# A change to a kernel

A Trainium2 kernel in raw Bass. Each change is traced through the code before it is run; then its result is given, and at the end why.

## The inputs

The reference program's inputs, by name, type and shape:

~~~text
x: float32 [128, 64, 128]
ctx_1024: float32 [128, 64, 128]
_lenS2: int32 [128]
mask_BxS_bf1: bool [128, 64]
L0_attn_WQ: float32 [128, 128]
L0_attn_bQ: float32 [128]
L0_attn_WK: float32 [128, 128]
L0_attn_bK: float32 [128]
L0_attn_WV: float32 [128, 128]
L0_attn_bV: float32 [128]
L0_attn_WO: float32 [8, 128]
L0_attn_bO: float32 [128]
L0_xattn_Wq: float32 [128, 128]
L0_xattn_bq: float32 [128]
L0_xattn_Wk: float32 [128, 128]
L0_xattn_bk: float32 [128]
L0_xattn_Wv: float32 [128, 128]
L0_xattn_bv: float32 [128]
L0_xattn_Wo: float32 [128, 128]
L0_xattn_bo: float32 [128]
L0_ffn_w1: float32 [512, 128]
L0_ffn_conv_w: float32 [512, 1, 3]
L0_ffn_conv_b: float32 [512]
L0_ffn_w2: float32 [128, 512]
L1_attn_Wq: float32 [128, 128]
L1_attn_bq: float32 [128]
L1_attn_Wk: float32 [128, 128]
L1_attn_bk: float32 [128]
L1_attn_Wv: float32 [128, 128]
L1_attn_bv: float32 [128]
L1_attn_Wo: float32 [128, 128]
L1_attn_bo: float32 [128]
L1_attn_gamma: float32 [128]
L1_attn_beta: float32 [128]
L1_xattn_Wq: float32 [128, 128]
L1_xattn_bq: float32 [128]
L1_xattn_Wk: float32 [128, 128]
L1_xattn_bk: float32 [128]
L1_xattn_Wv: float32 [128, 128]
L1_xattn_bv: float32 [128]
L1_xattn_Wf: float32 [128, 128]
L1_xattn_bf: float32 [128]
L1_ffn_router_w: float32 [8, 128]
L1_ffn_gate_proj: float32 [8, 128, 352]
L1_ffn_up_proj: float32 [8, 128, 352]
L1_ffn_down_proj: float32 [8, 352, 128]
L2_attn_ln1_w: float32 [4, 128]
L2_attn_tm_mix_k: float32 [4, 1, 1, 128]
L2_attn_tm_mix_v: float32 [4, 1, 1, 128]
L2_attn_tm_mix_r: float32 [4, 1, 1, 128]
L2_attn_tm_k_w: float32 [4, 128, 128]
L2_attn_tm_v_w: float32 [4, 128, 128]
L2_attn_tm_r_w: float32 [4, 128, 128]
L2_attn_tm_o_w: float32 [4, 128, 128]
L2_attn_time_decay: float32 [4, 128]
L2_attn_time_first: float32 [4, 128]
L2_attn_ln2_w: float32 [4, 128]
L2_attn_cm_mix_k: float32 [4, 1, 1, 128]
L2_attn_cm_mix_r: float32 [4, 1, 1, 128]
L2_attn_cm_k_w: float32 [4, 512, 128]
L2_attn_cm_v_w: float32 [4, 128, 512]
L2_attn_cm_r_w: float32 [4, 128, 128]
L2_attn_lnf_w: float32 [128]
L2_xattn_W: float32 [128, 128]
L2_xattn_b: float32 [128]
L2_ffn_Wg: float32 [128, 8]
L2_ffn_bg: float32 [8]
L2_ffn_W1: float32 [8, 128, 512]
L2_ffn_b1: float32 [8, 512]
L2_ffn_W2: float32 [8, 512, 128]
L2_ffn_b2: float32 [8, 128]
L3_attn_Wq: float32 [128, 128]
L3_attn_bq: float32 [128]
L3_attn_Wk: float32 [128, 128]
L3_attn_bk: float32 [128]
L3_attn_Wv: float32 [128, 128]
L3_attn_bv: float32 [128]
L3_attn_rel_emb: float32 [16, 511]
L3_xattn_Wq1: float32 [128, 512]
L3_xattn_Wk1: float32 [128, 512]
L3_xattn_Wv1: float32 [128, 512]
L3_xattn_Wk2: float32 [128, 512]
L3_xattn_Wv2: float32 [128, 512]
L3_xattn_Wo: float32 [512, 128]
L3_xattn_bo: float32 [128]
L3_ffn_slot_query: float32 [1, 16, 128]
L3_ffn_d_Wq: float32 [128, 128]
L3_ffn_d_Wk: float32 [128, 128]
L3_ffn_d_Wv: float32 [128, 128]
L3_ffn_d_Wo: float32 [128, 128]
L3_ffn_d_bq: float32 [128]
L3_ffn_d_bk: float32 [128]
L3_ffn_d_bv: float32 [128]
L3_ffn_d_bo: float32 [128]
L3_ffn_c_Wq: float32 [128, 128]
L3_ffn_c_Wk: float32 [128, 128]
L3_ffn_c_Wv: float32 [128, 128]
L3_ffn_c_Wo: float32 [128, 128]
L3_ffn_c_bq: float32 [128]
L3_ffn_c_bk: float32 [128]
L3_ffn_c_bv: float32 [128]
L3_ffn_c_bo: float32 [128]
L3_ffn_e_ln_g: float32 [16, 128]
L3_ffn_e_ln_b: float32 [16, 128]
L3_ffn_e_W1: float32 [16, 128, 512]
L3_ffn_e_b1: float32 [16, 512]
L3_ffn_e_Wg: float32 [16, 128, 512]
L3_ffn_e_bg: float32 [16, 512]
L3_ffn_e_W2: float32 [16, 512, 128]
L3_ffn_e_b2: float32 [16, 128]
~~~

## The kernel

This version passes the check below. Parts that the changes do not touch are left out, as marked.

~~~python
from contextlib import ExitStack
import numpy as np
import concourse.bass as bass
from concourse import mybir
F32 = mybir.dt.float32
U8 = mybir.dt.uint8
I32 = mybir.dt.int32
ALU = mybir.AluOpType
ACT = mybir.ActivationFunctionType
AX = mybir.AxisListType.X
P = 128
B, S = 128, 64
# ... lines 13 to 24 left out
    def sb(self, name, shape, dt=F32):
        return self.ctx.enter_context(self.nc.sbuf_tensor(f"{self.name}_{name}", shape, dt))
# ... lines 27 to 31 left out
    def sem(self, name):
        self.semaphores.append(self.nc.alloc_semaphore(f"{self.name}_{name}"))
        return self.semaphores[-1]
# ... lines 35 to 48 left out
    def __init__(self, s, name, width, k, mean, var, eps, after=None):
        self.width, self.k, self.mean, self.var = width, k, mean, var
        self.eps = k["eps5"] if eps == 1e-5 else k["eps6"]
# ... lines 52 to 95 left out
    for _, _, step, at in sorted(steps, key=lambda s: s[:2]):
# ... lines 97 to 109 left out
def interleaved(*groups):
    order = sorted((start + (m - first) * period + place, g, j, m) for g, (first, turns, start, period, steps) in enumerate(groups)
                   for j, (place, _) in enumerate(steps) for m in range(first, first + turns))
    for _, g, j, m in order:
        groups[g][4][j][1](m)
# ... lines 115 to 142 left out
def mha(nc, k, name, cross, w, col, scale, at, out_mult=1.0, has_wo=True, add_q=False, bias=None,
        rowmask=None, centred=True, arriving=None, early=None, ahead=(), in_place=False):
    CT = 256
    NB, NT = CT // S, T // CT
    with ExitStack() as ctx:
# ... lines 148 to 151 left out
        bias_sb = s.sb("bias", [P, 16 * S]) if bias is not None else None
# ... lines 153 to 162 left out
        ps = ctx.enter_context(nc.psum_tensor(f"{name}_ps", [P, 8, BANK], F32))
# ... lines 164 to 175 left out
        PERIOD, place = at
# ... lines 177 to 205 left out
        def log_then_exp(act, dst, from_psum, first, second, t, power, eps=None):
# ... lines 207 to 517 left out
def wide_mha(nc, k, name, cross, w, col, scale, at, out_mult=1.0, has_wo=True, add_q=False, bias=None,
        rowmask=None, centred=True, arriving=None, early=None, ahead=(), by_dve=()):
    CT = 256
    NB, NT = CT // S, T // CT
    with ExitStack() as ctx:
# ... lines 523 to 526 left out
        bias_sb = s.sb("bias", [P, 16 * S]) if bias is not None else None
# ... lines 528 to 537 left out
        ps = ctx.enter_context(nc.psum_tensor(f"{name}_ps", [P, 8, BANK], F32))
# ... lines 539 to 551 left out
        PERIOD, place = at
# ... lines 553 to 572 left out
        def log_then_exp(act, dst, from_psum, first, second, t, power, eps=None):
# ... lines 574 to 578 left out
            act.activation(dst, dst, ACT.Exp, scale=power).then_inc(second, 1)
        @block.sync
        def _(sp):
            if early is None:
                for tile, part in zip(W, w):
                    sp.dma_start(tile[:], part).then_inc(loaded, 16)
# ... lines 585 to 639 left out
        def _(pe):
# ... lines 641 to 716 left out
            def variance(t):
                pe.wait_ge(sq_ready, t + 1)
                pe.matmul(ps[:, 7, CT:2 * CT], k["avg"][:], sq[t % 2][:], start=True, stop=True).then_inc(var_mm, 1)
# ... lines 720 to 746 left out
        def _(act):
# ... lines 748 to 761 left out
            def exponentials(half):
                def step(t):
                    e = E[t % 2][:, 16 * half:16 * half + 16, :]
                    act.wait_ge(sub_ready[half], t + 1)
                    act.activation(e, e, ACT.Exp).then_inc(exp_ready[half], 1)
# ... lines 767 to 772 left out
            def square(t):
# ... lines 774 to 778 left out
                if centred:
                    act.activation(sq[t % 2][:], r[t % 2][:], ACT.Square).then_inc(sq_ready, 1)
                else:
                    act.activation(sq[t % 2][:], ps[:, 7, 0:CT], ACT.Square, bias=bo[:]).then_inc(sq_ready, 1)
# ... lines 783 to 793 left out
        def _(dve):
            dve.tensor_scalar(bk[:], column("bk"), scale, None, ALU.mult).then_inc(bk_ready, 1)
# ... lines 796 to 871 left out
def quantised_ffn(nc, k, early):
    CT, NS, HT = 512, 4, 4
    NT, CLOSE_AFTER = T // CT, 5
    with ExitStack() as ctx:
# ... lines 876 to 886 left out
        ps = ctx.enter_context(nc.psum_tensor("L0_ffn_ps", [P, 8, BANK], F32))
# ... lines 888 to 927 left out
        def _(pe):
            def turn_tokens(t):
# ... lines 930 to 934 left out
                if t == 0:
                    pe.wait_ge(w_abs, 2)
                    pe.matmul(ps[:, 0, 0:2], k["avg"][:], wsum[:], start=True, stop=True).then_inc(w_total, 1)
# ... lines 938 to 995 left out
            def widen(t):
                pe.wait_ge(rs_ready, t // 4 + 1)
                pe.wait_ge(var_ready, min(t + CLOSE_AFTER, NT - 1) + 1)
                if t >= 1:
                    pe.wait_ge(closed, t)
                for j in range(NS):
                    c0 = NS * t + j
                    m = pe.matmul(ps[:, 7, j * P:(j + 1) * P], rs[:, c0:c0 + 1].to_broadcast([P, P]), ident[:],
                                  start=True, stop=True)
                m.then_inc(wide_mm, 1)
# ... lines 1006 to 1010 left out
        def _(act):
# ... lines 1012 to 1018 left out
            def quantise_tokens(t):
# ... lines 1020 to 1023 left out
                for j in range(NS):
                    m = act.activation(xq[u][:, j, :], ps[:, 6, j * P:(j + 1) * P], ACT.Identity, bias=half_round[:],
                                       scale=qs[u][:, 0, j:j + 1])
# ... lines 1027 to 1040 left out
            def silu(half):
                def step(t):
                    part = c[t % 2][:, 2 * half:2 * half + 2, :]
                    act.wait_ge(c_ready[half], t + 1)
                    act.activation(part, part, ACT.Silu).then_inc(silu_ready[half], 1)
# ... lines 1046 to 1066 left out
            def square(t):
# ... lines 1068 to 1070 left out
                act.activation(sq[t % 2][:], x_of(t), ACT.Square).then_inc(sq_ready, 1)
            def rstd(t):
                if t % 4 < 3:
                    return
                part = slice(NS * (t - 3), NS * (t + 1))
                act.wait_ge(var_ready, t + 1)
                act.preload_act_table_set("natural_log_exp_and_others")
                act.activation(rs[:, part], var[:, part], ACT.Ln, bias=k["eps5"]).then_inc(ln_ready, 1)
                act.wait_ge(ln_ready, t // 4 + 1)
                act.activation(rs[:, part], rs[:, part], ACT.Exp, scale=-0.5).then_inc(rs_ready, 1)
# ... lines 1081 to 1086 left out
        def _(dve):
            dve.memset(half_round[:], ROUND).then_inc(round_set, 1)
            def token_scales(u, j, part, src, sem, t):
                dve.tensor_reduce(amax[u][:, j, part], src, AX, ALU.max, apply_absolute_value=True).then_inc(sem, 1)
# ... lines 1091 to 1094 left out
                dve.reciprocal(qs[u][:, j, part], qinv[u][:, j, part]).then_inc(sem, 1)
# ... lines 1096 to 1173 left out
def linear_attention(nc, k, early, col):
    CT, NS = 512, 4
    NB, NT = CT // S, T // CT
    with ExitStack() as ctx:
# ... lines 1178 to 1183 left out
        kv, at = s.sbs("kv", [P, 2, NS, P]), s.sbs("at", [P, CT])
        ra, sa, h, rb, sb = (s.sbs(n, [P, CT]) for n in ("ra", "sa", "h", "rb", "sb"))
        ps = ctx.enter_context(nc.psum_tensor("L1_attn_ps", [P, 8, BANK], F32))
# ... lines 1187 to 1208 left out
        def _(pe):
# ... lines 1210 to 1265 left out
            def variance_a(t):
# ... lines 1267 to 1269 left out
                pe.matmul(ps[:, 7, :], k["avg"][:], sa[t % 2][:], start=True, stop=True).then_inc(va_mm, 1)
# ... lines 1271 to 1274 left out
            def variance_b(t):
                pe.wait_ge(sqb_ready, t + 1)
                pe.wait_ge(lna_ready, t + 1)
                pe.matmul(ps[:, 7, :], k["avg"][:], sb[t % 2][:], start=True, stop=True).then_inc(vb_mm, 1)
# ... lines 1279 to 1282 left out
        def _(act):
            act.preload_act_table_set("natural_log_exp_and_others")
            def exp_keys(t):
                u = t % 2
                act.wait_ge(k_low, t + 1)
                act.activation(low_k[u][:], low_k[u][:], ACT.Exp).then_inc(k_exp, 1)
            def exp_queries(t):
                u = t % 2
                act.wait_ge(q_low, t + 1)
                act.activation(low_q[u][:], low_q[u][:], ACT.Exp).then_inc(q_exp, 1)
            def square_keys(t):
# ... lines 1294 to 1296 left out
                act.activation(ks[t % 2][:], fk[t % 2][:], ACT.Square).then_inc(k_sq, 1)
            def key_scale(t):
                act.wait_ge(ks_mm, t + 1)
                act.activation(ks[t % 2][:], ps[:, 3, :], ACT.Ln, bias=k["eps6"]).then_inc(ks_ln, 1)
                act.wait_ge(ks_ln, t + 1)
                act.activation(ks[t % 2][:], ks[t % 2][:], ACT.Exp, scale=-0.5).then_inc(ks_ready, 1)
# ... lines 1303 to 1312 left out
            def square_a(t):
# ... lines 1314 to 1316 left out
                act.activation(sa[t % 2][:], ra[t % 2][:], ACT.Square).then_inc(sqa_ready, 1)
            def rstd_a(t):
                act.wait_ge(va_mm, t + 1)
                act.activation(sa[t % 2][:], ps[:, 7, :], ACT.Ln, bias=k["eps6"]).then_inc(lna_ready, 1)
                act.wait_ge(lna_ready, t + 1)
                act.activation(sa[t % 2][:], sa[t % 2][:], ACT.Exp, scale=-0.5).then_inc(rsa_ready, 1)
            def square_b(t):
# ... lines 1324 to 1326 left out
                act.activation(sb[t % 2][:], rb[t % 2][:], ACT.Square).then_inc(sqb_ready, 1)
            def rstd_b(t):
                act.wait_ge(vb_mm, t + 1)
                act.activation(sb[t % 2][:], ps[:, 7, :], ACT.Ln, bias=k["eps5"]).then_inc(lnb_ready, 1)
                act.wait_ge(lnb_ready, t + 1)
                act.activation(sb[t % 2][:], sb[t % 2][:], ACT.Exp, scale=-0.5).then_inc(rsb_ready, 1)
# ... lines 1333 to 1404 left out
def routed_experts(nc, k, d, name, early, ahead=()):
    gated = name == "L1_ffn"
    NE, NT, RING = 8, T // P, 8
    SLOTS = 2 * NT + NE
    TURNS = SLOTS // RING
    F = d[name + "_up"].shape[2]
    FT = -(-F // P)
    rows = [min(P, F - P * a) for a in range(FT)]
    UP = 2 * F if gated else F
    CT, NQ, QT = 4 * P, T // (4 * P), 4
    xrows = nc.dram_tensor(name + "_xrows", (T, P), F32, kind="Internal").ap()
    yrows = nc.dram_tensor(name + "_yrows", ((2 * NT + SLOTS) * P, P), F32, kind="Internal").ap()
    with ExitStack() as ctx:
        s = Scope(nc, ctx, name)
        wide = s.sb("wide", [P, P + NE])
# ... lines 1420 to 1424 left out
        iota, ticket, before, total_of, resets, dump, rank = (
            k[x] for x in ("iota", "ticket", "before", "ones", "resets", "dump", "rank"))
        lg, pr, hot1, hot2, eq, both, slot, upto = (s.sb(x, [P, NE, NT]) for x in (
            "lg", "pr", "hot1", "hot2", "eq", "both", "slot", "upto"))
        small = s.sb("small", [P, 6, NT])
# ... lines 1430 to 1449 left out
        ps = s.psum("ps")
# ... lines 1451 to 1470 left out
        def _(sp):
# ... lines 1472 to 1484 left out
            for v in range(RING):
                sp.wait_ge(scattered[v], 16 * TURNS)
# ... lines 1487 to 1511 left out
        def _(pe):
            pe.wait_ge(wide_ready, 1)
            for g, js in enumerate(parts3):
                if g >= 4:
                    pe.wait_ge(tok_ready, g - 3)
                for a, j in enumerate(js):
                    r = pe.matmul(ps[0][:, g % 4, a * (P + NE):(a + 1) * (P + NE)], xres[:, j * P:(j + 1) * P], wide[:],
# ... lines 1519 to 1533 left out
            def tokens(t):
                pe.wait_ge(gathered[t % RING], 16 * (t // RING + 1))
                pe.wait_ge(xT_ready, t + 1)
                pe.transpose(ps[0][:, 3, 0:P], xg[t % RING][:], ident[:]).then_inc(x_mm, 1)
# ... lines 1538 to 1564 left out
            staggered(SLOTS, 1, (0, tokens), (1.1, expand), (2.75, turn), (4.4, contract))
# ... lines 1566 to 1574 left out
            def variance(q):
# ... lines 1576 to 1578 left out
                pe.matmul(ps[q // 2 % 2][:, 2 + q % 2, :], k["avg"][:], sq[q % 3], start=True, stop=True) \
# ... lines 1580 to 1582 left out
        def _(act):
# ... lines 1584 to 1595 left out
            def centre(first, last):
                for n in range(first, last):
# ... lines 1598 to 1601 left out
                    act.activation(mT[0][0:height, 0:P], block, ACT.Copy, scale=-1.0 / P, accum_out=mean[0:height, j:j + 1]) \
# ... lines 1603 to 1607 left out
            act.activation(pr[:], lg[:], ACT.Exp).then_inc(exp_ready, 1)
            act.wait_ge(second_ready, 1)
            act.activation(small[:, 3:5, :], small[:, 3:5, :], ACT.Exp).then_inc(exp_ready, 1)
            act.wait_ge(hi_ready, 2)
            for g in range(GROUPS):
                if g >= 2:
                    act.wait_ge(col_ready, g - 1)
                for n in range(3):
                    j = 8 * g + 5 + n
                    act.activation(apart[:, 3 * (g % 2) + n, :], iota[:], ACT.Square, bias=neg_hi[:, j:j + 1]).then_inc(apart_ready, 1)
                if g >= 3:
                    act.wait_ge(inv_mm, g - 2)
                for n in range(3):
                    j = 8 * g + 5 + n
                    act.wait_ge(apart_ready, 3 * g + n + 1)
                    h = act.activation(col_hot[g % 3][:, 5 + n, :], apart[:, 3 * (g % 2) + n, :], ACT.Relu,
                                       bias=ticket[:, j:j + 1], scale=neg_ticket[:, j:j + 1])
# ... lines 1625 to 1649 left out
            def weigh(q):
                v = q % 4
                act.wait_ge(y_loaded[v], 32 * (q // 4 + 1))
                for a in range(2):
                    j = 4 * q + a
                    z = act.activation(ya[v][:, a, :], ya[v][:, a, :], ACT.Identity, scale=wt[:, 0, j:j + 1])
                z.then_inc(weighed, 1)
            def square(q):
                act.wait_ge(xc_mm, q + 1)
                act.activation(sq[q % 3], ps[q // 2 % 2][:, q % 2, :], ACT.Square).then_inc(sq_ready, 1)
            def rstd(q):
# ... lines 1661 to 1663 left out
                act.activation(rs[q % 3], ps[q // 2 % 2][:, 2 + q % 2, :], ACT.Ln, bias=k["eps5"]).then_inc(ln_ready, 1)
                act.wait_ge(ln_ready, q + 1)
                act.activation(rs[q % 3], rs[q % 3], ACT.Exp, scale=-0.5).then_inc(rs_ready, 1)
            staggered(NQ, 2.7, (0, weigh), (3.3, square), (6.4, rstd))
        @block.vector
        def _(dve):
            dve.sem_inc(xT_ready, 1)
            dve.sem_inc(y_ready, 1)
            dve.tensor_copy(wide[:, P:P + NE], k[name + "_router"][:])
            dve.tensor_copy(wide[:, 0:P], ident[:]).then_inc(wide_ready, 1)
# ... lines 1674 to 1687 left out
            def first_of(marked, hot):
                then(dve.tensor_reduce(small[:, 5, :], over_experts(marked), AX, ALU.max))
                dve.tensor_tensor(hot[:], rank3, by_token(small[:, 5, :]), ALU.is_equal).then_inc(hot_ready, 1)
            then(dve.memset(small[:, 3, :], 0.0))
# ... lines 1692 to 1702 left out
            then(dve.tensor_reduce(small[:, 0, :], over_experts(lg), AX, ALU.max))
            dve.tensor_tensor(lg[:], lg[:], by_token(small[:, 0, :]), ALU.subtract).then_inc(shifted, 1)
# ... lines 1705 to 1709 left out
            dve.tensor_reduce(small[:, 4, :], over_experts(slot), AX, ALU.max).then_inc(route, 1)
            steps[0] += 1
            dve.wait_ge(route, steps[0])
            then(dve.tensor_tensor(eq[:], slot[:], by_token(small[:, 4, :]), ALU.is_equal))
# ... lines 1714 to 1768 left out
            then(dve.tensor_reduce(small[:, 1, :], over_experts(pr), AX, ALU.add))
            then(dve.reciprocal(small[:, 2, :], small[:, 1, :]))
            then(dve.tensor_tensor(wt[:], small[:, 3:5, :], small[:, 2:3, :].to_broadcast([P, 2, NT]), ALU.mult))
            if gated:
                then(dve.tensor_tensor(small[:, 3, :], wt[:, 0, :], wt[:, 1, :], ALU.add))
                then(dve.reciprocal(small[:, 4, :], small[:, 3, :]))
                then(dve.tensor_tensor(wt[:], wt[:], small[:, 4:5, :].to_broadcast([P, 2, NT]), ALU.mult))
# ... lines 1776 to 1824 left out
def rwkv(nc, k, d, ahead=()):
    NL, CT = 4, 512
    NT, NB, S1, FT = T // CT, CT // S, S + 1, 4
    TURNS, PERIOD = NL * NT, 17.9
    END, END_PERIOD = TURNS * PERIOD + -1.0, 7.184657726639579
    LOW, GAP, RANGE = -1e38, 40.0, -40.0
    with ExitStack() as ctx:
        s = Scope(nc, ctx, "L2_attn", flights=1)
        xw = s.sb("xw", [P, T])
        now, old = s.sb("now", [P, NL * 3, P]), s.sb("old", [P, NL * 3, P])
        rnow = s.sb("rnow", [P, NL, P])
        wo, wck, wcv = s.sb("wo", [P, NL, P]), s.sb("wck", [P, NL, FT * P]), s.sb("wcv", [P, NL, FT, P])
        col = s.sb("col", [P, NL, 9])
        tnow, told, cnow, cold = (s.sb("tnow", [P, NL, 3]), s.sb("told", [P, NL, 3]), s.sb("cnow", [P, NL, 2]),
                                  s.sb("cold", [P, NL, 2]))
# ... lines 1840 to 1845 stand in the diff
        gv, dn, er, er2, mix, rmix, rmix2 = (s.sb(x, [P, CT]) for x in ("gv", "dn", "er", "er2", "mix", "rmix", "rmix2"))
        kmix, = (s.sb(x, [P, CT]) for x in ("kmix",))
        rl = s.sb("rl", [P, FT, CT])
        ps = s.psum("ps")[0]
        col_loaded, w_steps, rate_exp, ready = (s.sem(x) for x in ("col_loaded", "w_steps", "rate_exp", "ready"))
        w_loaded = [s.sem(f"w_loaded{l}") for l in range(NL)]
        sq1, var1_mm, ln1, rs1, h1, k_mm, v_mm, r_mm, rc, er_exp, er_ready, mx = (s.sem(x) for x in (
            "sq1", "var1_mm", "ln1", "rs1", "h1", "k_mm", "v_mm", "r_mm", "rc", "er_exp", "er_ready", "mx"))
        ab_arg, ab_ready, g_raw, g_arg, g_ready, bv_ready, den_ready, num_ready, gv_ready, top, low, low_r = (
            s.sem(x) for x in ("ab_arg", "ab_ready", "g_raw", "g_arg", "g_ready", "bv_ready", "den_ready", "num_ready",
                               "gv_ready", "top", "low", "low_r"))
        ln_low, rec, wkv, o_mm, xc2, sq2, var2_mm, ln2, rs2, h2, half_mix, mixed = (s.sem(x) for x in (
            "ln_low", "rec", "wkv", "o_mm", "xc2", "sq2", "var2_mm", "ln2", "rs2", "h2", "half_mix", "mixed"))
        half_kmix, kmixed = (s.sem(x) for x in ("half_kmix", "kmixed"))
        half_rmix, rmixed, half_rmix2, rmixed2 = (s.sem(x) for x in ("half_rmix", "rmixed", "half_rmix2", "rmixed2"))
# ... lines 1861 to 1866 stand in the diff
        LOADS = 6
        def at(m):
# ... lines 1869 to 1875 left out
        def tokens(t):
            return t.rearrange("p b t -> p (b t)")
        @block.sync
        def _(sp):
# ... lines 1880 to 1882 left out
            for l in range(NL):
# ... lines 1884 to 1886 left out
                    sp.dma_start(tile[:, l, :], wkvro[l, :, j, :]).then_inc(w_loaded[l], 16)
                sp.dma_start(wck[:, l, :], d["L2_attn_wck"][l]).then_inc(w_loaded[l], 16)
# ... lines 1889 to 1901 stand in the diff
            def keys(m):
                pe.wait_ge(kmixed, m + 1)
# ... lines 1904 to 1906 left out
                if m:
                    pe.wait_ge(ab_arg, m)
                    pe.wait_ge(g_raw, m)
                pe.matmul(ps[:, 2, :], now[:, 3 * at(m)[0], :], kmix[:], start=True, stop=True).then_inc(k_mm, 1)
            def values(m):
                pe.wait_ge(h1, m + 1)
# ... lines 1913 to 1916 left out
            def receptance(m):
                pe.wait_ge(rmixed, m + 1)
                if m:
                    pe.wait_ge(rc, m)
                pe.matmul(ps[:, 4, :], now[:, 3 * at(m)[0] + 2, :], rmix[:], start=True, stop=True).then_inc(r_mm, 1)
# ... lines 1922 to 1939 stand in the diff
            def receptance2(m):
                l = at(m)[0]
# ... lines 1942 to 1945 left out
            def contract(m, half):
                pe.wait_ge((sra, srb)[half], m + 1)
                if not half:
                    pe.wait_ge(rrc, m + 1)
                for a in (2 * half, 2 * half + 1):
                    r = pe.matmul(ps[:, 7, :], wcv[:, at(m)[0], a, :], rl[:, a, :], start=(a == 0), stop=(a == FT - 1))
# ... lines 1952 to 1955 left out
            def end_sum(m):
                e = m - TURNS
                bank = 2 + e % 2
                pe.wait_ge(h1, m + 1)
                if e == 0:
                    pe.wait_ge(ab_arg, TURNS)
                    pe.wait_ge(g_raw, TURNS)
                elif e == 1:
                    pe.wait_ge(bv_ready, TURNS)
                    pe.wait_ge(gv_ready, TURNS)
                else:
                    pe.wait_ge(eclosed, e - 1)
                pe.matmul(ps[:, bank, :], center[:], xres[:, e * CT:(e + 1) * CT], start=True, stop=False)
                pe.matmul(ps[:, bank, :], endw[:], hp1[:, :, 1:S1], start=False, stop=True).then_inc(er_mm, 1)
            def end_variance2(m):
                e = m - TURNS
                pe.wait_ge(esq2, e + 1)
                if e:
# ... lines 1974 to 1980 stand in the diff
                            (60.2, lambda m: hidden(m, 1)), (63.6, lambda m: contract(m, 0)),
                            (65.1, lambda m: contract(m, 1)), (70.0, centred))),
                        (TURNS, NT, END, END_PERIOD, ((-1.7, variance1), (11.9, end_sum), (14.7, end_variance2))))
        @block.scalar
        def _(act):
            act.preload_act_table_set("natural_log_exp_and_others")
            act.wait_ge(col_loaded, 32)
            act.activation(rate[:], col[:, :, 4], ACT.Exp).then_inc(rate_exp, 1)
            def square1(m):
                if m >= NT:
                    act.wait_ge(xc3, m - NT + 1)
                if m:
                    act.wait_ge(var1_mm, m)
                act.activation(sqa[:], before(m), ACT.Square).then_inc(sq1, 1)
# ... lines 1995 to 2004 stand in the diff
                if m % NT == 0:
                    act.wait_ge(ready, m // NT + 1)
                if m:
                    act.wait_ge(r_mm, m)
                act.activation(flat(rmix[:]), hp1[:, :, 1:S1], ACT.Identity, scale=tnow[:, l, 2:3]).then_inc(half_rmix, 1)
            def half_mixed_k(m):
                l = at(m)[0]
                act.wait_ge(h1, m + 1)
# ... lines 2013 to 2016 left out
                act.activation(flat(kmix[:]), hp1[:, :, 1:S1], ACT.Identity, scale=tnow[:, l, 0:1]).then_inc(half_kmix, 1)
            def exp_r(m):
                act.wait_ge(rc, m + 1)
                act.activation(er[:], er[:], ACT.Exp, scale=-1.0).then_inc(er_exp, 1)
            def ln_r(m):
                act.wait_ge(er_exp, m + 1)
                act.activation(er[:], er[:], ACT.Ln, bias=1.0).then_inc(er_ready, 1)
            def exp_ab(m):
                act.wait_ge(ab_arg, m + 1)
                e2 = ex[:, 1:3, :, :].rearrange("p j b t -> p (j b) t")[:, :, 1:S]
                act.activation(e2, e2, ACT.Exp).then_inc(ab_ready, 1)
            def exp_g(m):
                act.wait_ge(g_arg, m + 1)
                act.activation(ex[:, 0, :, 1:S], ex[:, 0, :, 1:S], ACT.Exp).then_inc(g_ready, 1)
            def ln_denominator(m):
# ... lines 2032 to 2034 left out
                act.activation(tokens(dl[:]), dn[:], ACT.Ln).then_inc(ln_low, 1)
            def reciprocal(m):
                act.wait_ge(low_r, m + 1)
                act.activation(tokens(dl[:]), tokens(dl[:]), ACT.Exp, scale=-1.0).then_inc(rec, 1)
            def square2(m):
                act.wait_ge(xc2, m + 1)
                if m:
                    act.wait_ge(var2_mm, m)
                act.activation(sqb[:], xw[:, at(m)[1]], ACT.Square).then_inc(sq2, 1)
# ... lines 2044 to 2053 stand in the diff
                if m:
                    act.wait_ge(kkb_mm, m)
                act.activation(flat(mix[:]), hp2[:, :, 1:S1], ACT.Identity, scale=cnow[:, l, 0:1]).then_inc(half_mix, 1)
            def half_mixed_r2(m):
                l = at(m)[0]
                act.wait_ge(h2, m + 1)
                if m:
                    act.wait_ge(rr_mm, m)
                act.activation(flat(rmix2[:]), hp2[:, :, 1:S1], ACT.Identity, scale=cnow[:, l, 1:2]).then_inc(half_rmix2, 1)
            def rectified(m, half):
                act.wait_ge((kka_mm, kkb_mm)[half], m + 1)
# ... lines 2065 to 2073 stand in the diff
            def ln_rr(m):
                act.wait_ge(er2_exp, m + 1)
                act.activation(er2[:], er2[:], ACT.Ln, bias=1.0).then_inc(er2_ln, 1)
            def sigmoid_rr(m):
                act.wait_ge(er2_ln, m + 1)
                act.activation(er2[:], er2[:], ACT.Exp, scale=-1.0).then_inc(er2_ready, 1)
            def end_square2(m):
                e = m - TURNS
                act.wait_ge(er_mm, e + 1)
                if e:
                    act.wait_ge(evar2, e)
                else:
                    act.wait_ge(r_mm, TURNS)
                act.activation(rmix[:], ps[:, 2 + e % 2, :], ACT.Square).then_inc(esq2, 1)
            def end_rstd2(m):
# ... lines 2089 to 2105 stand in the diff
        @block.gpsimd
        def _(pool):
            def denominator(m):
# ... lines 2109 to 2113 left out
            def denominator_r(m):
                pool.wait_ge(ln_low, m + 1)
                pool.wait_ge(er_ready, m + 1)
                pool.tensor_tensor(tokens(dl[:]), er[:], tokens(dl[:]), ALU.add).then_inc(low_r, 1)
            def quotient(m):
                pool.wait_ge(rec, m + 1)
# ... lines 2120 to 2126 stand in the diff
                pool.tensor_tensor(hp2[:, :, 1:S1], flat(xw[:, at(m)[1]]), flat(rsb[:]), ALU.mult).then_inc(h2, 1)
            def numerator(m):
                pool.wait_ge(gv_ready, m + 1)
# ... lines 2130 to 2132 left out
            staggered(TURNS, PERIOD, (28.1, numerator), (19.2, denominator), (30.1, denominator_r), (34.9, quotient), (39.3, normal2))
        @block.vector
        def _(dve):
# ... lines 2136 to 2160 left out
            def prepare(l):
# ... lines 2162 to 2164 left out
                then(dve.tensor_reduce(wo_mean[:, l:l + 1], wo[:, l, :], AX, ALU.add))
                then(dve.tensor_scalar(wo_mean[:, l:l + 1], wo_mean[:, l:l + 1], 1.0 / P, None, ALU.mult))
                then(dve.tensor_scalar(wo[:, l, :], wo[:, l, :], wo_mean[:, l:l + 1], None, ALU.subtract))
# ... lines 2168 to 2174 stand in the diff
                    dve.wait_ge(kmixed, m)
                    dve.wait_ge(v_mm, m)
                    dve.wait_ge(rmixed, m)
                dve.tensor_tensor(hp1[:, :, 1:S1], flat(before(m)), flat(rsa[:]), ALU.mult).then_inc(h1, 1)
            def mix_r(m):
                l = at(m)[0]
                dve.wait_ge(half_rmix, m + 1)
                dve.scalar_tensor_tensor(flat(rmix[:]), hp1[:, :, 0:S], told[:, l, 2:3], flat(rmix[:]), ALU.mult, ALU.add) \
# ... lines 2183 to 2193 left out
            def running_max(m):
                dve.wait_ge(k_mm, m + 1)
                if m:
                    dve.wait_ge(ab_arg, m)
                    dve.wait_ge(g_raw, m)
                dve.tensor_tensor_scan(tokens(mm[:]), tokens(decay[:, at(m)[0], :, :]), ps[:, 2, :], LOW, ALU.add, ALU.max) \
                    .then_inc(mx, 1)
            def exponents_ab(m):
# ... lines 2202 to 2206 left out
                dve.scalar_tensor_tensor(ex[:, 1, :, 1:S], mm[:, :, 0:S - 1], rate[:, l:l + 1], mm[:, :, 1:S], ALU.add, ALU.subtract)
                dve.tensor_tensor(ex[:, 2, :, 1:S], flat(ps[:, 2, :])[:, :, 1:S], mm[:, :, 1:S], ALU.subtract).then_inc(ab_arg, 1)
            def exponent_g(m):
# ... lines 2210 to 2214 left out
                dve.scalar_tensor_tensor(ex[:, 0, :, 1:S], flat(ps[:, 2, :])[:, :, 1:S], col[:, l, 5:6], mm[:, :, 0:S - 1],
                                         ALU.add, ALU.subtract).then_inc(g_raw, 1)
            def clamp_g(m):
                dve.wait_ge(g_raw, m + 1)
# ... lines 2219 to 2225 left out
            def scan_den(m):
# ... lines 2227 to 2229 left out
                dve.tensor_tensor_scan(tokens(den[:]), tokens(ex[:, 1, :, :]), tokens(ex[:, 2, :, :]), 0.0, ALU.mult, ALU.add) \
                    .then_inc(den_ready, 1)
            def scan_num(m):
# ... lines 2233 to 2235 left out
                dve.tensor_tensor_scan(tokens(num[:]), tokens(ex[:, 1, :, :]), tokens(bv[:]), 0.0, ALU.mult, ALU.add) \
                    .then_inc(num_ready, 1)
            def bonus(m):
# ... lines 2239 to 2243 left out
            def residual1(m):
                dve.wait_ge(o_mm, m + 1)
                dve.tensor_tensor(xw[:, at(m)[1]], before(m), ps[:, 1, :], ALU.add).then_inc(xc2, 1)
            def mix_k(m):
# ... lines 2248 to 2250 left out
                    .then_inc(mixed, 1)
            def mix_r2(m):
                l = at(m)[0]
# ... lines 2254 to 2262 stand in the diff
                    dve.wait_ge(z_mm, m)
                dve.tensor_scalar(er2[:], ps[:, 7, :], -40.0, None, ALU.max).then_inc(rrc, 1)
            def gated(m):
                dve.wait_ge(er2_ready, m + 1)
                dve.wait_ge(vv_mm, 2 * m + 2)
                dve.tensor_tensor(er2[:], er2[:], ps[:, 7, :], ALU.mult).then_inc(z, 1)
            def residual2(m):
                dve.wait_ge(z_mm, m + 1)
# ... lines 2271 to 2283 stand in the diff
                        (TURNS, NT, END, END_PERIOD, ((10.2, normal1), (25.1, end_close))))
def padded_attention(nc, k, d, col, early, ahead):
    CT = 512
    NB, NP, NT, RING = CT // S, CT // P, T // CT, 4
    SCALE = float(P) ** -0.5
    with ExitStack() as ctx:
# ... lines 2290 to 2297 left out
        at, sq, rs = s.sbs("at", [P, CT]), s.sbs("sq", [P, CT]), s.sbs("rs", [P, CT])
        ps = ctx.enter_context(nc.psum_tensor("L2_xattn_ps", [P, 8, BANK], F32))
# ... lines 2300 to 2310 left out
        tokens = d["ctx_tokens"]
# ... lines 2312 to 2314 left out
        def _(sp):
            for stage in ahead:
                stage.load(sp)
            for t in range(NT):
                if t >= RING:
                    sp.wait_ge(o_mm, t - RING + 1)
                for j in range(2):
                    for half in range(2):
                        b = t * NB + 4 * j + 2 * half
                        sp.dma_start(ct[t % RING][64 * half:64 * half + 64, j, :, :],
                                     tokens[b:b + 2].rearrange("b k f -> k b f")).then_inc(ct_loaded[t % RING], 16)
# ... lines 2326 to 2334 left out
        def _(pe):
# ... lines 2336 to 2374 left out
            def variance(t):
# ... lines 2376 to 2378 left out
                pe.matmul(ps[:, 6, :], k["avg"][:], sq[t % 2][:], start=True, stop=True).then_inc(var_mm, 1)
# ... lines 2380 to 2382 left out
        def _(act):
            act.preload_act_table_set("natural_log_exp_and_others")
            def exponentials(t):
                act.wait_ge(sub_ready, t + 1)
                act.activation(E[t % 2][:], E[t % 2][:], ACT.Exp, scale=SCALE).then_inc(exp_ready, 1)
# ... lines 2388 to 2400 left out
            def square(t):
# ... lines 2402 to 2404 left out
                act.activation(sq[t % 2][:], x_of(t), ACT.Square).then_inc(sq_ready, 1)
            def rstd(t):
# ... lines 2407 to 2409 left out
                act.activation(rs[t % 2][:], ps[:, 6, :], ACT.Ln, bias=k["eps5"]).then_inc(ln_ready, 1)
                act.wait_ge(ln_ready, t + 1)
                act.activation(rs[t % 2][:], rs[t % 2][:], ACT.Exp, scale=-0.5).then_inc(rs_ready, 1)
# ... lines 2413 to 2415 left out
        def _(dve):
# ... lines 2417 to 2429 left out
            def by_pair(part):
                return part.rearrange("p (a o) -> p a o", o=1).to_broadcast([P, NP, S])
# ... lines 2432 to 2475 left out
def joint_attention(nc, k, early, col):
    CT, NB, HP, DJ = 256, 4, 4, 64
    INNER = 2 * HP * DJ
    NT = T // CT
    with ExitStack() as ctx:
# ... lines 2481 to 2489 left out
        ps = ctx.enter_context(nc.psum_tensor("L3_xattn_ps", [P, 8, BANK], F32))
# ... lines 2491 to 2536 left out
        def _(pe):
# ... lines 2538 to 2556 left out
            def scores(j):
                def step(t):
# ... lines 2559 to 2564 left out
                    for hp in range(HP):
                        for h2 in range(2):
                            for b2 in range(2):
                                b = 2 * j + b2
                                m = pe.matmul(to[64 * b2:64 * b2 + 64, h2, hp * P:(hp + 1) * P],
                                              Qt[u][64 * h2:64 * h2 + 64, hp, b * S:(b + 1) * S],
                                              Kt[u][64 * h2:64 * h2 + 64, hp, :, b * S:(b + 1) * S],
# ... lines 2572 to 2625 left out
        def _(act):
            act.preload_act_table_set("natural_log_exp_and_others")
            def copy_keys(name, src, mm, ready):
                def step(t):
                    act.wait_ge(mm, t + 1)
# ... lines 2631 to 2641 left out
            def exponent(j):
                def step(t):
                    act.wait_ge(sub_ready[j], t + 1)
                    act.activation(E[t % 2][:, j], E[t % 2][:, j], ACT.Exp).then_inc(exp_ready[j], 1)
# ... lines 2646 to 2657 left out
            def square(t):
# ... lines 2659 to 2661 left out
                act.activation(sq[t % 2][:], r[t % 2][:], ACT.Square).then_inc(sq_ready, 1)
            def log_var(t):
# ... lines 2664 to 2666 left out
                act.activation(rs[t % 2][:], ps[:, 6 + t % 2, CT:2 * CT], ACT.Ln, bias=k["eps5"]).then_inc(ln_ready, 1)
            def rstd(t):
                act.wait_ge(ln_ready, t + 1)
                act.activation(rs[t % 2][:], rs[t % 2][:], ACT.Exp, scale=-0.5).then_inc(rs_ready, 1)
# ... lines 2671 to 2747 left out
def slot_experts(nc, k, d, col, out, stored):
    CT, NP, NS, NE, FT = 512, 4, 16, 16, 4
    NB, NT, HELD = CT // S, T // CT, 8
# ... lines 2751 to 2774 left out
def slot_gather(nc, k, d, cc, x_of, slots, load_expert, ecol, ecol_loaded):
    CT, NP, NS = 512, 4, 16
    NB, NT, HELD = CT // S, T // CT, 8
# ... lines 2778 to 2790 left out
        D, half = s.sbs("D", [P, NB, 8, NS]), s.sbs("half", [P, NB, 4, NS])
        ps = ctx.enter_context(nc.psum_tensor("L3_gather_ps", [P, 8, BANK], F32))
# ... lines 2793 to 2956 left out
def slot_mlps(nc, k, slots, load_expert, w, w_loaded, ecol, ecol_loaded, ahead):
    NS, NE, FT, HELD, NQ = 16, 16, 4, 8, 4
    w1, wg, w2 = w
    with ExitStack() as ctx:
# ... lines 2961 to 2964 left out
        ps = ctx.enter_context(nc.psum_tensor("L3_mlps_ps", [P, 8, BANK], F32))
# ... lines 2966 to 2979 left out
        def _(pe):
            for q in range(NQ):
                pe.matmul(ps[:, q, :], k["center"][:], flat[:, q * BANK:(q + 1) * BANK], start=True, stop=True).then_inc(xc_mm, 1)
            for q in range(NQ):
                pe.wait_ge(sq_ready, q + 1)
                pe.matmul(ps[:, 4 + q, :], k["avg"][:], rs[q][:], start=True, stop=True).then_inc(var_mm, 1)
# ... lines 2986 to 3007 left out
        def _(act):
            act.preload_act_table_set("natural_log_exp_and_others")
            for q in range(NQ):
                act.wait_ge(xc_mm, q + 1)
                act.activation(rs[q][:], ps[:, q, :], ACT.Square).then_inc(sq_ready, 1)
            for q in range(NQ):
                act.wait_ge(var_mm, q + 1)
                act.activation(rs[q][:], ps[:, 4 + q, :], ACT.Ln, bias=k["eps5"]).then_inc(ln_ready, 1)
            for q in range(NQ):
                act.wait_ge(ln_ready, q + 1)
                act.activation(rs[q][:], rs[q][:], ACT.Exp, scale=-0.5).then_inc(rs_ready, 1)
# ... lines 3019 to 3031 left out
        def _(dve):
# ... lines 3033 to 3036 left out
            def scale(e):
# ... lines 3038 to 3054 left out
def slot_combine(nc, k, early, cc, x_of, slots, out, stored):
    CT, NP, NS = 512, 4, 16
    NB, NT = CT // S, T // CT
    SCALE = DH ** -0.5
    ident = k["ident"]
    with ExitStack() as ctx:
# ... lines 3061 to 3069 left out
        at, sq, rs = s.sbs("at", [P, CT]), s.sbs("sq", [P, CT]), s.sbs("rs", [P, CT])
        ps = ctx.enter_context(nc.psum_tensor("L3_combine_ps", [P, 8, BANK], F32))
# ... lines 3072 to 3088 left out
        def _(pool):
# ... lines 3090 to 3092 left out
            def own_heads(to, tile, t):
                part = tile[:, :, t * NB:(t + 1) * NB].rearrange("p s (b o) -> p b o s", o=1).to_broadcast([P, NB, 8, NS])
# ... lines 3095 to 3111 left out
        def _(pe):
# ... lines 3113 to 3175 left out
            def variance(t):
                pe.wait_ge(sq_ready, t + 1)
                pe.matmul(ps[:, 7, :], k["avg"][:], sq[t % 2][:], start=True, stop=True).then_inc(var_mm, 1)
# ... lines 3179 to 3182 left out
        def _(act):
# ... lines 3184 to 3187 left out
            def copy_queries(t):
# ... lines 3189 to 3191 left out
                act.activation(Qt[t % 2][:], ps[:, 5, :], ACT.Identity, bias=b_in[:], scale=SCALE).then_inc(q_ready, 1)
# ... lines 3193 to 3200 left out
            def exponentials(t):
                act.wait_ge(sub_ready, t + 1)
                act.activation(E[t % 2][:], E[t % 2][:], ACT.Exp).then_inc(exp_ready, 1)
# ... lines 3204 to 3209 left out
            def square(t):
# ... lines 3211 to 3213 left out
                act.activation(sq[t % 2][:], x_of(t), ACT.Square).then_inc(sq_ready, 1)
            def rstd(t):
# ... lines 3216 to 3218 left out
                act.activation(rs[t % 2][:], ps[:, 7, :], ACT.Ln, bias=k["eps5"]).then_inc(ln_ready, 1)
                act.wait_ge(ln_ready, t + 1)
                act.activation(rs[t % 2][:], rs[t % 2][:], ACT.Exp, scale=-0.5).then_inc(rs_ready, 1)
# ... lines 3222 to 3443 left out
~~~

## The check

Each version is built for the chip and then run in the instruction-level simulator with its race detector on. The run must end, and the outputs must be finite and agree with the reference within bounds. A version can fail by a data race, a semaphore race, a deadlock, NaN or inf, wrong values, a read of memory that it has not written, or a refusal by the build. The simulator fills memory that was never written with NaN and refuses most reads of bytes that still belong to an earlier tile.

## Change 1, to the kernel above

~~~diff
--- before.py
+++ after.py
@@ -1840,6 +1840,7 @@
         rate, decay = s.sb("rate", [P, NL]), s.sb("decay", [P, NL, NB, S])
         wo_mean, lnf, endw = s.sb("wo_mean", [P, NL]), s.sb("lnf", [P, 1]), s.sb("endw", [P, P])
         sqa, rsa, sqb, rsb = (s.sb(x, [P, CT]) for x in ("sqa", "rsa", "sqb", "rsb"))
+        va, vb, ve = (s.sb(x, [P, P]) for x in ("va", "vb", "ve"))
         hp1, hp2 = s.sb("hp1", [P, NB, S1]), s.sb("hp2", [P, NB, S1])
         mm, num, den, dl = (s.sb(x, [P, NB, S]) for x in ("mm", "num", "den", "dl"))
         ex, bv = s.sb("ex", [P, 3, NB, S]), s.sb("bv", [P, NB, S])
@@ -1861,6 +1862,7 @@
         kka_mm, kkb_mm, rr_mm, relu, sra, srb, vv_mm, rrc, er2_exp, er2_ln, er2_ready, z, z_mm, xc3 = (s.sem(x) for x in (
             "kka_mm", "kkb_mm", "rr_mm", "relu", "sra", "srb", "vv_mm", "rrc", "er2_exp", "er2_ln", "er2_ready", "z",
             "z_mm", "xc3"))
+        wide1, wide2, ewide = (s.sem(x) for x in ("wide1", "wide2", "ewide"))
         er_mm, esq2, evar2, eln2, ers2, eclosed = (s.sem(x) for x in ("er_mm", "esq2", "evar2", "eln2", "ers2", "eclosed"))
         block = ctx.enter_context(nc.Block())
         xres, center, avg, eps = k["x"], k["center"], k["avg"], k["eps5"]
@@ -1889,13 +1891,41 @@
                 sp.dma_start(wcv[:, l, :, :], d["L2_attn_wcv"][l].rearrange("(a p) o -> p a o", p=P)).then_inc(w_loaded[l], 16)
             for stage in ahead:
                 stage.load(sp)
+            def widen(small, wide, landed):
+                for j in range(4):
+                    sp.dma_start(wide[:, j * P:(j + 1) * P], small[32 * j:32 * j + 1, :].to_broadcast([P, P])).then_inc(landed, 16)
+            def widen1(m):
+                sp.wait_ge(rs1, m + 1)
+                if m:
+                    sp.wait_ge(h1, m)
+                widen(va, rsa[:], wide1)
+            def widen2(m):
+                sp.wait_ge(rs2, m + 1)
+                if m:
+                    sp.wait_ge(h2, m)
+                widen(vb, rsb[:], wide2)
+            def end_widen(m):
+                e = m - TURNS
+                sp.wait_ge(ers2, e + 1)
+                if e:
+                    sp.wait_ge(eclosed, e)
+                else:
+                    sp.wait_ge(ab_arg, TURNS)
+                    sp.wait_ge(g_raw, TURNS)
+                widen(ve, tokens(mm[:]), ewide)
+            interleaved((0, TURNS, 0, PERIOD, ((-5.0, widen1), (41.0, widen2))),
+                        (TURNS, NT, END, END_PERIOD, ((-1.0, widen1), (14.0, end_widen))))
         @block.tensor
         def _(pe):
+            def mean_square(to, squares):
+                for j in range(4):
+                    r = pe.matmul(to[32 * j:32 * j + 32, :], avg[:, 0:32], squares[:, j * P:(j + 1) * P], start=True, stop=True)
+                return r
             def variance1(m):
                 pe.wait_ge(sq1, m + 1)
                 if m:
                     pe.wait_ge(ln1, m)
-                pe.matmul(ps[:, 0, :], avg[:], sqa[:], start=True, stop=True).then_inc(var1_mm, 1)
+                mean_square(ps[:, 0, 0:P], sqa).then_inc(var1_mm, 1)
             def mixed_in(bank, j, l):
                 pe.matmul(ps[:, bank, :], now[:, 3 * l + j, :], hp1[:, :, 1:S1], start=True, stop=False)
                 return pe.matmul(ps[:, bank, :], old[:, 3 * l + j, :], hp1[:, :, 0:S], start=False, stop=True)
@@ -1922,18 +1952,20 @@
             def output(m):
                 pe.wait_ge(wkv, m + 1)
                 if m:
-                    pe.wait_ge(ln2, m)
+                    pe.wait_ge(xc2, m)
                 pe.matmul(ps[:, 1, :], wo[:, at(m)[0], :], gv[:], start=True, stop=True).then_inc(o_mm, 1)
             def variance2(m):
                 pe.wait_ge(sq2, m + 1)
-                pe.matmul(ps[:, 1, :], avg[:], sqb[:], start=True, stop=True).then_inc(var2_mm, 1)
+                if m:
+                    pe.wait_ge(ln2, m)
+                mean_square(ps[:, 0, P:2 * P], sqb).then_inc(var2_mm, 1)
             def hidden(m, half):
                 pe.wait_ge(mixed, m + 1)
                 if half:
                     pe.wait_ge(relu, 2 * m + 1)
                 elif m:
                     pe.wait_ge(xc3, m)
-                    pe.wait_ge(srb, m)
+                    pe.wait_ge(relu, 2 * m)
                 for a in (2 * half, 2 * half + 1):
                     r = pe.matmul(ps[:, 5 + a % 2, :], wck[:, at(m)[0], a * P:(a + 1) * P], mix[:], start=True, stop=True)
                 r.then_inc((kka_mm, kkb_mm)[half], 1)
@@ -1974,7 +2006,7 @@
                     pe.wait_ge(eln2, e)
                 else:
                     pe.wait_ge(rc, TURNS)
-                pe.matmul(ps[:, 4, :], avg[:], rmix[:], start=True, stop=True).then_inc(evar2, 1)
+                mean_square(ps[:, 4, 0:P], rmix).then_inc(evar2, 1)
             interleaved((0, TURNS, 0, PERIOD, (
                             (-4.1, variance1), (15.7, keys), (18.4, values), (22.3, receptance), (39.6, output),
                             (44.8, variance2), (54.9, lambda m: hidden(m, 0)), (54.2, receptance2),
@@ -1995,10 +2027,10 @@
             def rstd1(m):
                 act.wait_ge(var1_mm, m + 1)
                 if m:
-                    act.wait_ge(h1, m)
-                act.activation(rsa[:], ps[:, 0, :], ACT.Ln, bias=eps).then_inc(ln1, 1)
+                    act.wait_ge(wide1, 64 * m)
+                act.activation(va[:], ps[:, 0, 0:P], ACT.Ln, bias=eps).then_inc(ln1, 1)
                 act.wait_ge(ln1, m + 1)
-                act.activation(rsa[:], rsa[:], ACT.Exp, scale=-0.5).then_inc(rs1, 1)
+                act.activation(va[:], va[:], ACT.Exp, scale=-0.5).then_inc(rs1, 1)
             def half_mixed_r(m):
                 l = at(m)[0]
                 act.wait_ge(h1, m + 1)
@@ -2044,10 +2076,10 @@
             def rstd2(m):
                 act.wait_ge(var2_mm, m + 1)
                 if m:
-                    act.wait_ge(h2, m)
-                act.activation(rsb[:], ps[:, 1, :], ACT.Ln, bias=eps).then_inc(ln2, 1)
+                    act.wait_ge(wide2, 64 * m)
+                act.activation(vb[:], ps[:, 0, P:2 * P], ACT.Ln, bias=eps).then_inc(ln2, 1)
                 act.wait_ge(ln2, m + 1)
-                act.activation(rsb[:], rsb[:], ACT.Exp, scale=-0.5).then_inc(rs2, 1)
+                act.activation(vb[:], vb[:], ACT.Exp, scale=-0.5).then_inc(rs2, 1)
             def half_mixed(m):
                 l = at(m)[0]
                 act.wait_ge(h2, m + 1)
@@ -2065,9 +2097,10 @@
                 if m:
                     act.wait_ge(vv_mm, 2 * m - 1 + half)
                 act.activation(rl[:, 2 * half:2 * half + 2, :], ps[:, 5:7, :], ACT.Relu).then_inc(relu, 1)
-            def squared(m):
-                act.wait_ge(relu, 2 * m + 1)
-                act.activation(rl[:, 0:2, :], rl[:, 0:2, :], ACT.Square).then_inc(sra, 1)
+            def squared(m, half):
+                act.wait_ge(relu, 2 * m + 1 + half)
+                part = rl[:, 2 * half:2 * half + 2, :]
+                act.activation(part, part, ACT.Square).then_inc((sra, srb)[half], 1)
             def exp_rr(m):
                 act.wait_ge(rrc, m + 1)
                 act.activation(er2[:], er2[:], ACT.Exp, scale=-1.0).then_inc(er2_exp, 1)
@@ -2089,17 +2122,14 @@
                 e = m - TURNS
                 act.wait_ge(evar2, e + 1)
                 if e:
-                    act.wait_ge(eclosed, e)
-                else:
-                    act.wait_ge(ab_arg, TURNS)
-                    act.wait_ge(g_raw, TURNS)
-                act.activation(tokens(mm[:]), ps[:, 4, :], ACT.Ln, bias=eps).then_inc(eln2, 1)
+                    act.wait_ge(ewide, 64 * e)
+                act.activation(ve[:], ps[:, 4, 0:P], ACT.Ln, bias=eps).then_inc(eln2, 1)
                 act.wait_ge(eln2, e + 1)
-                act.activation(tokens(mm[:]), tokens(mm[:]), ACT.Exp, scale=-0.5).then_inc(ers2, 1)
+                act.activation(ve[:], ve[:], ACT.Exp, scale=-0.5).then_inc(ers2, 1)
             interleaved((0, TURNS, 0, PERIOD, (
                             (-21.7, square1), (13.2, half_mixed_r), (5.9, half_mixed_k), (-6.4, rstd1), (26.1, exp_r), (26.2, ln_r),
                             (24.1, ln_denominator), (16.4, exp_ab), (16.9, exp_g), (30.2, reciprocal),
-                            (37.0, square2), (39.2, rstd2), (44.3, half_mixed), (42.1, half_mixed_r2), (52.5, lambda m: rectified(m, 0)), (53.7, squared),
+                            (37.0, square2), (39.2, rstd2), (44.3, half_mixed), (42.1, half_mixed_r2), (52.5, lambda m: rectified(m, 0)), (53.7, lambda m: squared(m, 0)), (61.0, lambda m: squared(m, 1)),
                             (56.8, lambda m: rectified(m, 1)),
                             (56.0, exp_rr), (59.1, ln_rr), (59.9, sigmoid_rr))),
                         (TURNS, NT, END, END_PERIOD, ((-12.6, square1), (-2.2, rstd1), (7.8, end_square2), (12.9, end_rstd2))))
@@ -2120,7 +2150,7 @@
                 pool.wait_ge(top, m + 1)
                 pool.tensor_tensor(gv[:], gv[:], tokens(dl[:]), ALU.mult).then_inc(wkv, 1)
             def normal2(m):
-                pool.wait_ge(rs2, m + 1)
+                pool.wait_ge(wide2, 64 * (m + 1))
                 if m:
                     pool.wait_ge(mixed, m)
                     pool.wait_ge(rmixed2, m)
@@ -2168,7 +2198,7 @@
                 dve.sem_inc(ready, 1)
             prepare(0)
             def normal1(m):
-                dve.wait_ge(rs1, m + 1)
+                dve.wait_ge(wide1, 64 * (m + 1))
                 if m > TURNS:
                     dve.wait_ge(er_mm, m - TURNS)
                 elif m:
@@ -2254,9 +2284,6 @@
                 dve.wait_ge(half_rmix2, m + 1)
                 dve.scalar_tensor_tensor(flat(rmix2[:]), hp2[:, :, 0:S], cold[:, l, 1:2], flat(rmix2[:]), ALU.mult, ALU.add) \
                     .then_inc(rmixed2, 1)
-            def squared(m):
-                dve.wait_ge(relu, 2 * m + 2)
-                dve.tensor_tensor(rl[:, 2:4, :], rl[:, 2:4, :], ps[:, 5:7, :], ALU.mult).then_inc(srb, 1)
             def clamp_rr(m):
                 dve.wait_ge(rr_mm, m + 1)
                 if m:
@@ -2271,13 +2298,13 @@
                 dve.tensor_tensor(xw[:, at(m)[1]], xw[:, at(m)[1]], ps[:, 5, :], ALU.add).then_inc(xc3, 1)
             def end_close(m):
                 e = m - TURNS
-                dve.wait_ge(ers2, e + 1)
+                dve.wait_ge(ewide, 64 * (e + 1))
                 dve.wait_ge(er_mm, e + 1)
                 dve.tensor_tensor(xres[:, e * CT:(e + 1) * CT], ps[:, 2 + e % 2, :], tokens(mm[:]), ALU.mult).then_inc(eclosed, 1)
             interleaved((0, TURNS, 0, PERIOD, (
                             (14.5, normal1), (24.0, mix_r), (15.6, mix_key), (32.7, clamp_r), (21.0, running_max), (22.7, exponents_ab),
                             (23.0, exponent_g), (24.7, clamp_g), (27.7, weighted), (28.8, scan_den), (31.7, scan_num),
-                            (33.1, bonus), (46.4, residual1), (57.9, mix_k), (55.5, mix_r2), (67.7, squared),
+                            (33.1, bonus), (46.4, residual1), (57.9, mix_k), (55.5, mix_r2),
                             (62.1, clamp_rr),
                             (73.2, gated), (75.7, residual2))),
                         (1, NL - 1, PERIOD, PERIOD, ((-20.1, prepare),)),
~~~

### Trace

1. Hunks in order.
 - H1 adds SBUF tensors `va`, `vb`, `ve`, each [128,128] F32.
 - H2 adds semaphores `wide1`, `wide2`, `ewide`.
 - H3 gives SP the broadcasting DMAs and adds `mean_square` on PE; `variance1` goes to bank 0, columns 0:128.
 - H4: `output` waits `xc2` instead of `ln2`; `variance2` moves from bank 1 to bank 0, columns 128:256; `hidden` waits `relu` instead of `srb`.
 - H5: `end_variance2` writes bank 4, columns 0:128.
 - H6 and H7: `rstd1` and `rstd2` work on `va` and `vb`.
 - H8 to H9: `squared` gets a second half on ACT at place 61.0; `end_rstd2` works on `ve`.
 - H10 to H13: Pool and DVE wait on the wide semaphores; the DVE `squared` is gone.

2. Shapes of `mean_square`. `avg[:, 0:32]` is stationary [128,32] and `squares[:, j*P:(j+1)*P]` is moving [128,128], so the output is [32,128] at partitions 0, 32, 64 and 96. These are legal column tiles. Each start=True clears bits only in its own bank × quadrant, and no accumulation is open there. Row 32j then holds the means of tokens 128j to 128j+127. `small[32*j:32*j+1, :]` copied to all partitions at columns 128j restores the old layout. The Ln and Exp cover all 128 rows, and all four quadrants were written. No unwritten read appears.

3. The DMAs. Four transfers of +16 make 64 per turn. Can later increments meet an earlier wait? `widen1(m)` waits `h1` >= m, and `normal1(m-1)` produced that after waiting `wide1` >= 64m. So turn 1 issues only after 64 arrived, turn 2 only after 128. The full count means that all four landed. `widen2` is chained through `h2` the same way, and `end_widen` through `eclosed`. `rstd1` overwrites `va` only after `wide1` >= 64m, so the source reads are finished. The source repeats one row; the Trainium skill's DMA page allows a source to repeat.

4. SP queue order against a cycle. In time relative to turn m: `widen1(m+2)` 30.8, `widen2(m)` 41.0, `widen1(m+3)` 48.7. `widen1(m+3)` needs `h1` >= m+3, from `normal1(m+2)` at 50.3 on DVE, and that needs `wide1` of m+2, issued at 30.8. `widen2(m+1)` follows at 58.9, and its data comes from `residual1(m+1)` at 64.3, later than `normal1(m+2)` on DVE. At the end, relative to turn TURNS-3, `end_widen(0)` stands at 66.7, `end_widen(1)` at 73.9 and `widen2(TURNS-1)` at 76.8. `end_widen(1)` needs `end_close(0)`, at 77.8 on DVE, ahead of `residual1(TURNS-1)` at 82.2. No cycle shows.

5. The relu path. `squared(m,1)` waits `relu` >= 2m+2 and writes `rl[:, 2:4, :]` in place; `contract(m,1)` waits `srb`. Banks 5 and 6 lose their DVE multiplier reader, so `hidden(m,0)` needs only `relu` >= 2m and `xc3` >= m. Both are printed. Bank 1 is now read only by `residual1`, and `output` waits `xc2` >= m for it. Sound.

6. Bank 0 now has two writes by PE and two reads by ACT. First direction: can `variance2(m)` write while ACT reads columns 0:128 in `rstd1`? ACT order is `rstd1(m+2)` at 29.4, `square2(m)` at 37.0, `rstd2(m)` at 39.2, `rstd1(m+3)` at 47.3. `variance2(m)` waits `sq2` >= m+1, and before `square2(m)` ACT itself waited `ln1` for m+2. `rstd1(m+3)` comes after `rstd2(m)`, which waits `var2_mm`. This direction is ordered.

7. Second direction: can `variance1(m+3)` write columns 0:128 while `rstd2(m)` reads columns 128:256? PE order is `variance2(m)` at 44.8, `contract(m-1,0)` at 45.7, `contract(m-1,1)` at 47.2, `variance1(m+3)` at 49.6. In a middle trip, m=5, `contract(4,1)` waits `srb` >= 5. Its producer `squared(4,1)` is at 43.1 relative to m, behind `rstd2(5)` at 39.2, whose Ln ACT has awaited through `ln2`. So a middle trip is ordered, though only by way of `srb`.

8. First trip, m=0. There is no `contract(-1, ...)`. Absolute places on PE are `output(0)` 39.6, `receptance(1)` 40.2, `variance2(0)` 44.8, `variance1(3)` 49.6, `keys(2)` 51.5. Nothing stands between `variance2(0)` and `variance1(3)`. `variance1(3)` waits `sq1` >= 4 and `ln1` >= 3. `square1(3)` is at -21.7 + 53.7 = 32.0 and `rstd1(2)` at 29.4, both ahead of `rstd2(0)` at 39.2 on ACT. Since `variance2(0)` already needed `square2(0)` at 37.0, both counts have normally been reached when PE gets there.

9. The pair is thus `act.activation(vb[:], ps[:, 0, P:2 * P], ACT.Ln, ...)` of turn 0, released by `var2_mm` = 1, and the four matmuls of `variance1(3)` into `ps[:, 0, 0:P]`, which follow directly on PE. No semaphore leads from `ln2` = 1 to PE before `variance1(3)`: the `ln2` wait in `variance2` applies from m=1, and `output(1)`, at 57.5, no longer has one. The bytes are disjoint, but bank and quadrants are the same. The PSUM page of the Trainium skill says that a TensorE write and a ScalarE read in one bank × quadrant at the same time collide, at any address, and asks for semaphores by bank.

10. The tail, relative to turn TURNS-3. `variance1(TURNS+2)` at 65.4 has `contract(TURNS-3,1)` at 65.1 before it, with `squared` at 61.0 behind `rstd2(TURNS-2)` at 57.1. `variance1(TURNS+5)` at 86.9 has `contract(TURNS-2,1)` at 83.0. Both are ordered. Only the opening trip stays open.

11. Weighing. Layout, DMA counts, queue order and the relu path hold. The open fault is the unguarded bank 0 pair of step 9, and its two sides are released at nearly the same moment. It would be met early, at turn 0. The doubt is whether the detector judges by bank or by overlapping bytes; by bytes the version would run clean. The total of space is not printed, and growth is 1.5 KiB per partition. The forecast is a PSUM bank conflict.

Verdict before the run: it fails with a data race (chance of passing: 36 in 100).

### Result

The version was refused by the build.

~~~text
ValueError: Cannot broadcast partition dimension for SBTensorHandle or PSumTensorHandle
  line 1916, in _: interleaved((0, TURNS, 0, PERIOD, ((-5.0, widen1), (41.0, widen2))),
  line 114, in interleaved: groups[g][4][j][1](m)
  line 1901, in widen1: widen(va, rsa[:], wide1)
  line 1896, in widen: sp.dma_start(wide[:, j * P:(j + 1) * P], small[32 * j:32 * j + 1, :].to_broadcast([P, P])).then_inc(landed, 16)
~~~

## Trying a fix

The build refuses `small[32 * j:32 * j + 1, :].to_broadcast([P, P])` at line 1896, reached from `widen1`: `small` is SBUF tensor `va`, and the call expands its partition dimension from 1 to 128. The change's new `widen` line sets this off; `widen2` and `end_widen` share it. A repair has to repeat the row from memory without a partition dimension. A DRAM copy does so and keeps the DMAs and their 64 increments. It needs a full-count wait between store and loads, and separate areas for `va`, `vb`, `ve`, since their loads may be in flight together. The patch also closes step 9's pair: no wait on PE orders `variance1(3)` after the Ln of `rstd2(0)` in bank 0. A wait for `ln2`, capped at `TURNS`, supplies it.

~~~diff
--- before.py
+++ after.py
@@ -1863,5 +1863,6 @@
             "kka_mm", "kkb_mm", "rr_mm", "relu", "sra", "srb", "vv_mm", "rrc", "er2_exp", "er2_ln", "er2_ready", "z",
             "z_mm", "xc3"))
-        wide1, wide2, ewide = (s.sem(x) for x in ("wide1", "wide2", "ewide"))
+        wide1, wide2, ewide, spilled = (s.sem(x) for x in ("wide1", "wide2", "ewide", "spilled"))
+        spill = nc.dram_tensor("L2_attn_spill", (3 * P, P), F32, kind="Internal").ap()
         er_mm, esq2, evar2, eln2, ers2, eclosed = (s.sem(x) for x in ("er_mm", "esq2", "evar2", "eln2", "ers2", "eclosed"))
         block = ctx.enter_context(nc.Block())
@@ -1892,17 +1893,22 @@
             for stage in ahead:
                 stage.load(sp)
-            def widen(small, wide, landed):
+            spills = [0]
+            def widen(area, small, wide, landed):
+                sp.dma_start(spill[area * P:(area + 1) * P, :], small[:]).then_inc(spilled, 16)
+                spills[0] += 16
+                sp.wait_ge(spilled, spills[0])
                 for j in range(4):
-                    sp.dma_start(wide[:, j * P:(j + 1) * P], small[32 * j:32 * j + 1, :].to_broadcast([P, P])).then_inc(landed, 16)
+                    row = area * P + 32 * j
+                    sp.dma_start(wide[:, j * P:(j + 1) * P], spill[row:row + 1, :].to_broadcast([P, P])).then_inc(landed, 16)
             def widen1(m):
                 sp.wait_ge(rs1, m + 1)
                 if m:
                     sp.wait_ge(h1, m)
-                widen(va, rsa[:], wide1)
+                widen(0, va, rsa[:], wide1)
             def widen2(m):
                 sp.wait_ge(rs2, m + 1)
                 if m:
                     sp.wait_ge(h2, m)
-                widen(vb, rsb[:], wide2)
+                widen(1, vb, rsb[:], wide2)
             def end_widen(m):
                 e = m - TURNS
@@ -1913,5 +1919,5 @@
                     sp.wait_ge(ab_arg, TURNS)
                     sp.wait_ge(g_raw, TURNS)
-                widen(ve, tokens(mm[:]), ewide)
+                widen(2, ve, tokens(mm[:]), ewide)
             interleaved((0, TURNS, 0, PERIOD, ((-5.0, widen1), (41.0, widen2))),
                         (TURNS, NT, END, END_PERIOD, ((-1.0, widen1), (14.0, end_widen))))
@@ -1926,4 +1932,6 @@
                 if m:
                     pe.wait_ge(ln1, m)
+                if m >= 3:
+                    pe.wait_ge(ln2, min(m, TURNS) - 2)
                 mean_square(ps[:, 0, 0:P], sqa).then_inc(var1_mm, 1)
             def mixed_in(bank, j, l):
~~~

The broadcast now starts from a DRAM row, so the refused call is gone. SP waits for every store, and `h1`, `h2` and `eclosed` show that the previous loads of an area have landed before it is rewritten. The `ln2` wait asks for a Ln that stands earlier on ACT, so no cycle appears. Open risks are the four output positions up to partition 96, the SBUF total and left-out waits. Chance of passing: 66 in 100.

The patched version passed the check.

The run confirms that the build takes the row broadcast from `spill` and that the whole patched version passes, though not on a chip. The patch cures the refusal. It is not the only possible repair, though the text before the patch says that a repair "has to" repeat the row from memory without a partition dimension: the full `avg[:]` matmul that the change replaced also fills all 128 partitions, with no broadcast at all. The run did not test the `ln2` wait alone; by steps 7 and 10 it is needed only at m=3, so `m == 3` would serve. On SP, `sp.wait_ge(spilled, spills[0])` holds the later DMAs until each store lands.

## Why change 1 failed

The deciding rule is the builder's, and the message states it: `to_broadcast` may not stretch the partition dimension of an SBUF or PSUM handle. It applies while the SP block is being written, before any wait, bank or count matters. Before the change no such broadcast was needed: the matmul with the full `avg[:]` wrote the mean to all 128 partitions, so `rsa` and `rsb` came out of Ln and Exp already wide.

On a chip. The build refuses this version, so no program exists and nothing reaches a chip.

The trace in hindsight. The gap is in step 3. Step 2's layout is right provided that the copy can be made, and the patched version uses the same layout and passes. Step 3 closed the question of the source operand with the DMA page's remark that a source may repeat. That remark is about a DMA whose source names an element more than once; whether the builder will make such a pattern from an SBUF handle is a separate question, and step 3 did not ask it. Step 11 forecast a PSUM bank conflict, so the verdict named the wrong kind of failure.

The printed code gave a reason to ask. Its SBUF broadcasts stretch free dimensions only: `rs[:, c0:c0 + 1].to_broadcast([P, P])` keeps 128 partitions, and `small[:, 2:3, :].to_broadcast([P, 2, NT])` does too. The new line was the only one shown that stretched partitions.

Steps 6 to 10 found a second risk: `variance1(3)` writing bank 0 beside the turn 0 read in `rstd2`. Its place arithmetic recounts correctly, but no run reached it without a guard. The patched version orders the pair by `pe.wait_ge(ln2, min(m, TURNS) - 2)`, so its pass does not tell whether the detector would have reported it.

To carry over. When a change adds a DMA that broadcasts an on-chip tensor, check which dimension `to_broadcast` stretches: this builder refuses the partition dimension of an SBUF or PSUM handle, while it accepted the same broadcast from a DRAM row.
